# A change to a kernel

A Trainium2 kernel in raw Bass. Each change is traced through the code before it is run; then its result is given, and at the end why.

## The inputs

From the reference program:

~~~python
kernel_name = 'mk_vit_tower_d2_tok_img512_r4_03a5ab'
~~~

The reference program's inputs, by name, type and shape:

~~~text
x: float32 [64, 3, 224, 224]
L0_tok_W_main: float32 [64, 768]
L0_tok_b_main: float32 [64]
L0_tok_W_sx: float32 [16, 768]
L0_tok_b_sx: float32 [16]
L0_tok_W_sy: float32 [16, 768]
L0_tok_b_sy: float32 [16]
L0_tok_ln_g: float32 [128]
L0_tok_ln_b: float32 [128]
L0_attn_A: float32 [128]
L0_attn_B: float32 [128, 128]
L0_attn_C: float32 [128, 128]
L0_attn_D: float32 [128, 128]
L0_attn_Wg: float32 [128, 128]
L0_attn_bias_h: float32 [128]
L0_attn_bias_y: float32 [128]
L0_ffn_W: float32 [7, 160, 160]
L0_ffn_b: float32 [7, 160]
L1_attn_W_ih: float32 [256, 128]
L1_attn_W_hh: float32 [256, 256]
L1_attn_b_ih: float32 [256]
L1_attn_b_hh: float32 [256]
L1_attn_W_out: float32 [128, 256]
L1_attn_b_out: float32 [128]
L1_ffn_W1: float32 [8, 128, 256]
L1_ffn_b1: float32 [8, 256]
L1_ffn_W2: float32 [8, 256, 128]
L1_ffn_b2: float32 [8, 128]
L1_ffn_Wg: float32 [128, 8]
L1_ffn_bg: float32 [8]
~~~

## The kernel

This version passes the check below. Parts that the changes do not touch are left out, as marked.

~~~python
from contextlib import ExitStack
import concourse.bass as bass
import numpy as np
from concourse import mybir
F32 = mybir.dt.float32
BF16 = mybir.dt.bfloat16
U32 = mybir.dt.uint32
I32 = mybir.dt.int32
ALU = mybir.AluOpType
ACT = mybir.ActivationFunctionType
AX = mybir.AxisListType
P = 128
B, SIDE, PATCH = 64, 14, 16
ROW = B * SIDE
HALF = ROW // 2
TILES = ROW // P
KC = 3 * PATCH * PATCH // P
PADDED = B * (SIDE + 1)
GROUP = 4
NE = 8
TOKENS = SIDE * ROW
TS = 256
MT = TS // P
CAP = TOKENS + TS
NTILES = (TOKENS + NE * (TS - 1)) // TS
WIDE = 2 * P + 4
WEXP = 4 * P + 4
NBUF = 8
NFIN = 4
NOWHERE = 60000.0
EPS = 1e-5
HSCALE = float(P) ** -0.5
SPANS = ((0, 4), (4, TILES))
V_TOKB, V_A, V_BH, V_BY, V_BO, NVEC = range(6)
LOOP = (2, 8)
LINKS = 38
POOL_LINKS = 10
PLAN = [
    ["e", "o0"],
    ["finish_tok", "gates0", "o1"],
    ["open0", "gates1"],
    ["open1", "h4", "xp1"],
    ["scan", "d", "project0a"],
    ["h4_add", "project0b", "xp2"],
    ["h4_stats", "y0", "y1"],
    ["h2", "tok_stats", "project0c"],
    ["h2_add", "n1", "z5n", "z5", "xp3"],
    ["h2_stats", "project1a"],
    ["logits"],
    ["pick", "h1_stats", "z3n", "project1b"],
    ["z3", "prefix", "project1c"],
    ["place", "z1n", "xp0"],
]
JOBS = {"e": (("e", 0), ("e", 1), 1), "gates0": (("sigmoid", 0), ("inputs", 0), 1),
        "gates1": (("sigmoid", 1), ("inputs", 1), 1), "o0": (("o", 0), -1), "o1": (("o", 1), -1),
# ... lines 56 to 59 left out
PER_ROW = {"e": 2, "sigmoid": 2, "inputs": 2, "o": 2, "h4": 2, "y": 2, "h2": 2, "d": 2, "z5": 2,
           "logits": 1, "z3": 2, "prefix": 1, "project0": 1, "project1": 1}
GENERAL = 4
class Row:
    def __init__(self, base, off):
        self.base, self.off, self.par = base, off, off % 2
    def valid(self):
        return not isinstance(self.base, int) or 0 <= self.base + self.off < SIDE
    def shift(self, by):
        return Row(self.base, self.off + by)
    def first(self):
        return isinstance(self.base, int) and self.base + self.off == 0
    def early(self):
        return isinstance(self.base, int) and self.base + self.off < 2
    def index(self):
        return self.base + self.off
    def count(self, per_row, n):
        return self.base * per_row + (self.off * per_row + n)
    def pair_count(self, per_row):
        if isinstance(self.base, int):
            return per_row * ((self.base + self.off) // 2 + 1)
        return self.base * (per_row // 2) + per_row * (self.off // 2 + 1)
def bank_turns():
    turns = []
    for name in (name for group in PLAN for name in group if name in JOBS):
        *jobs, off = JOBS[name]
        turns += [(kind, number, off) for kind, number in jobs]
    return turns
def bank_of(kind, job):
    return [t[:2] for t in TURNS].index((kind, job)) % GENERAL
TURNS = bank_turns()
def build(nc, x, w_tok, w_attn, vectors, rows_gb, w_ih, w_hh, w_out, b_rnn, w_gate, b_gate,
          ident, first_ids, triangle, experts, places, out):
    with ExitStack() as ctx:
        def sb(name, shape, dt=F32):
            return ctx.enter_context(nc.sbuf_tensor(name, shape, dt))
        def psum(name):
            return ctx.enter_context(nc.psum_tensor(name, [P, 512], F32))
        def sem(name):
            return ctx.enter_context(nc.semaphore(name))
# ... lines 100 to 103 left out
        a_minus_1 = sb("a_minus_1", [P, 1])
# ... lines 105 to 120 left out
        free = sb("free", [P, NE])
# ... lines 122 to 127 left out
        sh = [sb(f"sh{i}", [P, PADDED]) for i in range(2)]
        tok = [sb(f"tok{i}", [P, ROW]) for i in range(2)]
        tokT = sb("tokT", [P, TILES, P])
        h1 = sb("h1", [P, TILES, P])
        z1 = sb("z1", [P, TILES, P])
        z1f = sb("z1f", [P, ROW])
        gate = sb("gate", [P, ROW])
        inp = sb("inp", [P, ROW])
        first_term = sb("first_term", [P, B])
        hs = [sb(f"hs{i}", [P, ROW]) for i in range(2)]
        ys = sb("ys", [P, ROW])
        h2 = sb("h2", [P, TILES, P])
        h3 = [sb(f"h3_{i}", [P, TILES, P]) for i in range(2)]
        z3 = sb("z3", [P, TILES, P])
        z3f = sb("z3f", [P, ROW])
        hr = [sb(f"hr{i}", [P, SIDE, 2, B]) for i in range(2)]
        hparts = [sb(f"hparts{i}", [P, 3, 2, B], BF16) for i in range(2)]
        rest = sb("rest", [P, 2, B])
# ... lines 146 to 152 left out
        place = sb("place", [P, TILES, NE])
# ... lines 154 to 161 left out
        tilef = {n: sb("tilef_" + n, [1, NTILES]) for n in ("place", "expert", "any")}
        tileu = {n: sb("tileu_" + n, [1, NTILES], U32) for n in ("place", "expert")}
        freeu = sb("freeu", [1, NE], U32)
# ... lines 165 to 168 left out
        after = NBUF * MT * WIDE
        fin = [flat[0][:, after + i * TS:after + (i + 1) * TS].rearrange("p (m f) -> p m f", f=P)
               for i in range(NFIN)]
        after = NBUF * WEXP
# ... lines 173 to 181 left out
        scale = {k: sb("scale_" + k, [P, TILES]) for k in ("tok", "h1", "h2", "h4", "h3")}
# ... lines 183 to 187 left out
        bank = [psum(f"bank{i}") for i in range(GENERAL)]
        pbank = [psum(f"pbank{i}") for i in range(2)]
        rbank = [psum(f"rbank{i}") for i in range(2)]
# ... lines 191 to 196 left out
        did = {p: sem("did_" + p) for p in PER_ROW}
        left = {p: sem("left_" + p) for p in PER_ROW}
        tok_done = sem("tok_done")
        stepped = sem("stepped")
        state_done = sem("state_done")
        part_done = [sem(f"part_done{i}") for i in range(3)]
        split_done = sem("split_done")
        bparts_in = sem("bparts_in")
        xp_done = sem("xp_done")
        v = {n: sem("v_" + n) for n in ("logits", "place")}
        moments_done = {k: sem("moments_" + k) for k in ("tok", "h1", "h2", "h4")}
        scaled = {k: sem("scaled_" + k) for k in ("tok", "h1", "h2", "h4")}
        affine = sem("affine")
        n1_done, z1_done, z3_done, h3_done, z5_done = (
            sem(n + "_done") for n in ("n1", "z1", "z3", "h3", "z5"))
        scattered = [sem("scattered0"), sem("scattered1")]
        tables_done, pads_in = sem("tables_done"), sem("pads_in")
        tile_in = [sem(f"tile_in{i}") for i in range(NBUF)]
        t_z, t_zt, t_h, t_hid, t_hid1, t_y, t_yt, t_o, t_fin = (
            sem("t_" + n) for n in ("z", "zt", "h", "hid", "hid1", "y", "yt", "o", "fin"))
# ... lines 217 to 223 left out
        def wv(i):
            return vec[:, i:i + 1]
        def slot(eng, s, piece, before_step):
            for j, group in enumerate(PLAN):
                if s.valid():
                    before_step(s, j)
                for name in group:
                    piece(s, name)
        def all_slots(eng, piece, step, before=lambda: None, steady=lambda: None):
            for n in range(-4, LOOP[0] + 1):
                slot(eng, Row(0, n), piece, step)
            before()
            with eng.Fori(LOOP[0], LOOP[1] - 1, 2) as base:
                for n in range(2):
                    slot(eng, Row(base, n + 1), piece, step)
                steady()
            for n in range(LOOP[1] + 1, SIDE + 1):
                slot(eng, Row(0, n), piece, step)
        def write_pads(eng, some):
            eng.wait_ge(tables_done, 1)
            for i in range(2):
                eng.wait_ge(scattered[i], 16 * TILES * SIDE // 2)
            for e in some:
                at = eng.value_load(freeu[0:1, e:e + 1], min_val=0, max_val=NE * CAP - TS)
                eng.dma_start(places[bass.ds(at, TS), :].rearrange("(p m) f -> p m f", m=MT),
                              pad[:]).then_inc(pads_in, 16)
        block = ctx.enter_context(nc.Block())
        @block.sync
        def _(sp):
            sp.dma_start(wtok[:], w_tok).then_inc(wtok_in, 16)
            sp.dma_start(xs[0][:], x[0]).then_inc(x_in[0], 16)
            for dst, src in [(wattn, w_attn), (vec, vectors), (gb, rows_gb), (wih, w_ih),
                             (whh, w_hh), (wout, w_out), (brow, b_rnn), (wgate, w_gate),
                             (bgate, b_gate), (eye, ident), (ids, first_ids), (tri32, triangle)]:
                sp.dma_start(dst[:], src).then_inc(weights_in, 16)
            sp.dma_start(xs[1][:], x[1]).then_inc(x_in[1], 16)
            sp.wait_ge(split_done, 1)
# ... lines 261 to 263 left out
            def piece(s, name):
# ... lines 265 to 269 left out
                if name == "finish_tok":
                    f, nxt = s.shift(2), s.shift(3)
                    if f.valid():
# ... lines 273 to 277 left out
                        s_in = shifts_in[f.par]
                        sp.dma_start(dst[64:80, 0:PADDED - 1], mine[80:96, 2:]).then_inc(s_in, 16)
                        sp.dma_start(dst[80:96, :], mine[64:80, 0:PADDED]).then_inc(s_in, 16)
                        below = yp[nxt.par][112:128, 1:] if nxt.valid() else zeros[0:16, :]
                        sp.dma_start(dst[96:112, :], below).then_inc(s_in, 16)
                        if nxt.valid():
                            if not f.first():
                                sp.wait_ge(tok_done, f.count(1, 0))
                            sp.dma_start(sh[nxt.par][112:128, :], mine[96:112, 1:])\
                                .then_inc(shifts_in[nxt.par], 16)
            all_slots(sp, piece, lambda s, j: None)
            write_pads(sp, range(0, NE, 2))
            sp.wait_ge(pads_in, 16 * NE)
            def load(t, i, first):
                if not first:
                    sp.wait_ge(t_fin, t - NBUF + 1)
                at = sp.value_load(tileu["place"][0:1, bass.ds(t, 1)], min_val=0,
                                   max_val=NE * CAP - TS)
                sp.dma_start(rows[i][:], places[bass.ds(at, TS), :].rearrange(
                    "(p m) f -> p m f", m=MT)).then_inc(tile_in[i], 16)
                e = sp.value_load(tileu["expert"][0:1, bass.ds(t, 1)], min_val=0, max_val=NE - 1)
                sp.dma_start(wexp[i][:], experts[bass.ds(e, 1), :, :].rearrange(
                    "e p w -> (e p) w")).then_inc(tile_in[i], 16)
# ... lines 301 to 306 left out
        def _(pe):
            pe.wait_ge(wtok_in, 16)
            def claim(s, name, job):
                t = [turn[:2] for turn in TURNS].index((name, job))
                before = [(s, b) for b in range(t - GENERAL, -1, -GENERAL)]
                before += [(s.shift(-1), b) for b in reversed(range(len(TURNS)))
                           if b % GENERAL == t % GENERAL]
                for at, b in before:
                    p, j, off = TURNS[b]
                    if at.shift(off).valid():
                        pe.wait_ge(left[p], at.shift(off).count(PER_ROW[p], j + 1))
                        break
                return bank[t % GENERAL]
            def transposes(s, r, name, src):
                for c, (a, b) in enumerate(SPANS):
                    dst = claim(s, name, c)
                    for m in range(a, b):
                        ins = pe.transpose(dst[:, (m - a) * P:(m - a + 1) * P], src(m), eye[:])
                    ins.then_inc(did[name], 1)
            def piece(s, name):
# ... lines 327 to 359 left out
                if name in ("y0", "y1") and u.valid():
# ... lines 361 to 366 left out
                    pe.matmul(dst[:, 0:HALF], wattn[:, 2, :],
                              hs[u.par][:, c * HALF:(c + 1) * HALF],
                              start=False, stop=True).then_inc(did["y"], 1)
                if name == "h2" and u.valid():
                    pe.wait_ge(left["y"], u.count(2, 2))
                    transposes(s, u, "h2", lambda m: ys[:, m * P:(m + 1) * P])
                if name == "z3" and u.valid():
                    pe.wait_ge(z3_done, u.count(1, 1))
                    transposes(s, u, "z3", lambda m: z3[:, m, :])
                if name in ("o0", "o1") and w.valid():
                    c = int(name[1])
                    pe.wait_ge(state_done, w.count(SIDE, SIDE))
                    dst = claim(s, "o", c)
                    for k in range(2):
                        states = hr[w.par][:, :, k, c * B // 2:(c + 1) * B // 2]\
                            .rearrange("p j b -> p b j")
                        ins = pe.matmul(dst[:, 0:HALF], wout[:, k, :], states,
                                        start=(k == 0), stop=(k == 1))
                    ins.then_inc(did["o"], 1)
                if name == "h4" and w.valid():
                    pe.wait_ge(left["o"], w.count(2, 2))
                    transposes(s, w, "h4", lambda m: os_[:, m * P:(m + 1) * P])
                if name == "z5" and w.valid():
# ... lines 390 to 399 left out
                if name == "prefix" and w.valid():
# ... lines 401 to 408 left out
                    for m in range(TILES):
                        ins = pe.matmul(dst[:, wide:wide + NE], ones[:],
                                        onehotb[:, m * NE:(m + 1) * NE],
                                        start=False, stop=(m == TILES - 1), skip_group_check=True)
                    ins.then_inc(did[name], 1)
            def inputs_of_group(r, g):
                if not r.valid():
                    return
                j = g * GROUP
                n = min(GROUP, SIDE - j)
                if g == 0:
                    pe.wait_ge(left["z3"], r.count(2, 2))
                last = r.count(SIDE, j - GROUP) if g else r.count(SIDE, -(SIDE % GROUP))
                if g or not r.first():
                    if not (r.first() and g == 1):
                        pe.wait_ge(state_done, last)
                inputs = z3f[:].rearrange("p (b j) -> p j b", j=SIDE)[:, j:j + n, :]
                at = rbank[g % 2][:].rearrange("p (j m b) -> p j m b", m=2, b=B)
                for m in range(2):
                    pe.matmul(at[:, 0:n, m, :], wih[:, m, :], inputs,
                              start=(m == 0), stop=False, skip_group_check=True)
                for m in range(2):
                    ins = pe.matmul(at[:, 0:n, m, :], bparts[:, m * P:(m + 1) * P],
                                    ones3[:, 0:n * B].rearrange("p (j b) -> p j b", b=B),
                                    start=False, stop=True, skip_group_check=True)
                ins.then_inc(xp_done, 1)
            def step(s, j):
                if s.first() and j == 0:
                    return
                base = (j % GROUP) * 2 * B
                for part in range(3):
                    pe.wait_ge(part_done[part], s.count(SIDE, j))
                    for m in range(2):
                        for k in range(2):
                            for other in range(3 - part):
                                ins = pe.matmul(
                                    rbank[j // GROUP % 2][:, base + m * B:base + (m + 1) * B],
                                    whhp[other][:, k, m, :],
                                    hparts[(j + 1) % 2][:, part, k, :],
                                    start=False, stop=True, skip_group_check=True)
                ins.then_inc(stepped, 1)
            all_slots(pe, piece, step)
            def turn(t, i, z, mid, y):
# ... lines 452 to 495 left out
        def _(act):
            act.wait_ge(weights_in, 16 * 12)
            act.wait_ge(zeroed, 1)
            def leave(r, name, job, dst, src, func=ACT.Identity, **kw):
                act.wait_ge(did[name], r.count(PER_ROW[name], job + 1))
                nc.scalar.activation(dst, src, func, **kw).then_inc(left[name], 1)
            def turn_bank(name, job):
                return bank[bank_of(name, job)]
            def leave_transposes(r, name, dst):
                for c, (a, b) in enumerate(SPANS):
                    leave(r, name, c, dst(a, b), turn_bank(name, c)[:, 0:(b - a) * P])
            def normalise(dst, src, key):
                for m in range(TILES):
                    ins = nc.scalar.activation(dst[:, m, 0:P], src[:, m, :], ACT.Identity,
                                               bias=shift[key][:, m:m + 1],
                                               scale=scale[key][:, m:m + 1])
                return ins
            def piece(s, name):
# ... lines 514 to 537 left out
                    c = int(name[1])
                    leave(u, "y", c, ys[:, c * HALF:(c + 1) * HALF],
                          turn_bank("y", c)[:, 0:HALF], bias=byscaled[:, 0:1], scale=HSCALE)
                if name == "n1" and d.valid():
                    if not d.first():
                        act.wait_ge(left["h2"], d.count(2, 0))
                    act.wait_ge(scaled["tok"], d.count(1, 1))
                    normalise(h1, tokT, "tok").then_inc(n1_done, 1)
                if name == "z1n" and d.valid():
                    act.wait_ge(scaled["h1"], d.count(1, 1))
                    if not d.first():
                        act.wait_ge(did["e"], d.count(2, 0))
                    normalise(z1, h1, "h1").then_inc(z1_done, 1)
                if name == "z3n" and u.valid():
                    act.wait_ge(scaled["h2"], u.count(1, 1))
                    if not u.first():
                        act.wait_ge(did["z3"], u.count(2, 0))
                    normalise(z3, h2, "h3").then_inc(z3_done, 1)
                    if not u.early():
                        act.wait_ge(left["h4"], u.count(2, -2))
                    normalise(h3[u.par], h2, "h2").then_inc(h3_done, 1)
                if name == "z5n" and w.valid():
                    act.wait_ge(scaled["h4"], w.count(1, 1))
                    mine = zh[w.par]
                    normalise(mine, mine[:, :, P:2 * P], "h4").then_inc(z5_done, 1)
                if name == "z3" and u.valid():
                    if not u.first():
                        act.wait_ge(xp_done, u.count(4, 0))
                    leave_transposes(u, "z3", lambda a, b: z3f[:, a * P:b * P])
                if name in ("o0", "o1") and w.valid():
# ... lines 568 to 574 left out
            def tile_z(t, n, first):
                act.wait_ge(t_z, t + 1)
                if not first:
                    act.wait_ge(t_h, 2 * (t - 1))
                nc.scalar.activation(zt[n % 2][:], bank[n % 2][:, 0:TS], ACT.Identity)\
                    .then_inc(t_zt, 1)
            def tile_rest(t, i, first):
                act.wait_ge(t_h, 2 * t + 1)
                if not first:
                    act.wait_ge(t_y, t - 1)
                nc.scalar.activation(hid[i % 2][:, 0, :], pbank[0][:, 0:TS], ACT.Relu,
                                     bias=wexp[i][:, 4 * P:4 * P + 1]).then_inc(t_hid, 1)
                act.wait_ge(t_y, t + 1)
                if not first:
                    act.wait_ge(t_o, t - 1)
                nc.scalar.activation(yt[i % 2][:], bank[2 + i % 2][:, 0:TS], ACT.Identity,
                                     bias=wexp[i][:, 4 * P + 2:4 * P + 3]).then_inc(t_yt, 1)
# ... lines 592 to 604 left out
        def _(pool):
            links = [0]
            def link(ins, s):
                links[0] += 1
                ins.then_inc(pool_chain, 1)
                if isinstance(s.base, int):
                    pool.wait_ge(pool_chain, links[0])
                else:
                    pool.wait_ge(pool_chain, (s.base - LOOP[0]) * POOL_LINKS + links[0])
            links_before = [0]
            def steady():
                turns = (LOOP[1] - LOOP[0]) // 2
                assert links[0] - links_before[0] == 2 * POOL_LINKS, links[0] - links_before[0]
                links[0] += (turns - 1) * 2 * POOL_LINKS
            pool.wait_ge(weights_in, 16 * 12)
            pool.wait_ge(consts_done, 1)
            def carry(cell=0, count=carried):
                nc.gpsimd.tensor_tensor(carrier[:, cell:cell + 1], carrier[:, 2:3],
                                        carrier[:, 2:3], ALU.add).then_inc(count, 1)
            def small(dst, a, b, op):
                return nc.gpsimd.tensor_tensor(dst[:], a[:], b[:], op)
            def scale_and_shift(s, r, key):
                pool.wait_ge(moments_done[key], r.count(1, 1))
                link(small(scale[key], veps[key], minus_half, ALU.pow), s)
                small(shift[key], minus_mean[key], scale[key], ALU.mult).then_inc(scaled[key], 1)
            def piece(s, name):
                u, w, d = s.shift(1), s.shift(-1), s.shift(2)
                if name == "tok_stats" and d.valid():
                    scale_and_shift(s, d, "tok")
                if name == "n1" and d.valid():
                    g = gb[:, 0, :].unsqueeze(1).broadcast_to([P, TILES, P])
                    b = gb[:, 1, :].unsqueeze(1).broadcast_to([P, TILES, P])
                    pool.wait_ge(n1_done, d.count(1, 1))
                    nc.gpsimd.tensor_tensor(h1[:], h1[:], g, ALU.mult).then_inc(affine, 1)
                    pool.wait_ge(affine, d.count(2, 1))
                    nc.gpsimd.tensor_tensor(h1[:], h1[:], b, ALU.add).then_inc(affine, 1)
                if name == "h1_stats" and d.valid():
                    scale_and_shift(s, d, "h1")
                if name == "h2_stats" and u.valid():
# ... lines 644 to 647 left out
                    link(nc.gpsimd.tensor_tensor(veps["h3"][:], veps["h3"][:], mv["h2"][:, :, 1],
                                                 ALU.mult), s)
# ... lines 650 to 667 left out
            def tile_out(t, i):
                pool.wait_ge(t_fin, t + 1)
                if not isinstance(t, int) or t:
                    pool.wait_ge(t_carried, t)
                carry(1, t_carried)
                for m in range(MT):
                    nc.gpsimd.indirect_dma_start(
                        out, bass.IndirectOffsetOnAxis(ap=fid[i % NFIN][:, m:m + 1], axis=0),
                        fin[i % NFIN][:, m, :], None, bounds_check=TOKENS - 1,
                        oob_is_err=False).then_inc(out_done[i % NFIN], 16)
# ... lines 678 to 685 left out
        def _(dve):
            links = [0]
            def link(ins, s=Row(0, 0)):
                links[0] += 1
                ins.then_inc(dve_chain, 1)
                if isinstance(s.base, int):
                    dve.wait_ge(dve_chain, links[0])
                else:
                    dve.wait_ge(dve_chain, (s.base - LOOP[0]) * LINKS + links[0])
# ... lines 695 to 729 left out
            def turn_bank(name, job):
                return bank[bank_of(name, job)]
            links_before = [0]
            def steady():
                turns = (LOOP[1] - LOOP[0]) // 2
                assert links[0] - links_before[0] == 2 * LINKS, links[0] - links_before[0]
                links[0] += (turns - 1) * 2 * LINKS
            def moments(s, key, src):
                for m in range(TILES):
                    ins = dve.bn_stats(stats[key][:, m, :], src[:, m, :])
                link(ins, s)
                dve.memset(scratch[:], 0.0).then_inc(scratched, 1)
                for m in range(TILES):
                    ins = dve.bn_aggr(mv[key][:, m, :], stats[key][:, m, :])
                link(ins, s)
                dve.tensor_scalar(minus_mean[key][:], mv[key][:, :, 0], -1.0, None, ALU.mult)
                dve.tensor_scalar(veps[key][:], mv[key][:, :, 1], EPS, None, ALU.add)\
                    .then_inc(moments_done[key], 1)
            def piece(s, name):
                u, w, d = s.shift(1), s.shift(-1), s.shift(2)
                if name == "finish_tok" and d.valid():
                    dve.wait_ge(shifts_in[d.par], d.pair_count(64))
                    dve.wait_ge(left["project1"], d.count(1, 1))
                    if not d.early():
                        dve.wait_ge(did["d"], d.count(2, -2))
                    own = yp[d.par][64:128, 1:].rearrange("p (b j) -> p b j", j=SIDE + 1)
                    other = sh[d.par][64:128, :].rearrange("p (b j) -> p b j", j=SIDE + 1)
                    dve.scalar_tensor_tensor(
                        tok[d.par][64:128, :].rearrange("p (b j) -> p b j", j=SIDE),
                        own[:, :, 0:SIDE], vec[64:128, 0:1], other[:, :, 0:SIDE],
                        ALU.add, ALU.add).then_inc(tok_done, 1)
                if name == "tok_stats" and d.valid():
                    dve.wait_ge(left["d"], d.count(2, 2))
                    moments(s, "tok", tokT)
                if name == "h1_stats" and d.valid():
                    dve.wait_ge(affine, d.count(2, 2))
                    moments(s, "h1", h1)
                if name in ("open0", "open1") and u.valid():
                    c = int(name[4])
                    cols = slice(c * HALF, (c + 1) * HALF)
                    dve.wait_ge(left["sigmoid"], u.count(2, c + 1))
                    link(dve.tensor_scalar(gate[:, cols], gate[:, cols], 0.05, 0.95,
                                           ALU.max, ALU.min), s)
                    dve.wait_ge(did["inputs"], u.count(2, c + 1))
                    dve.scalar_tensor_tensor(inp[:, cols], turn_bank("inputs", c)[:, 0:HALF],
                                             wv(V_BH), gate[:, cols], ALU.add, ALU.mult)\
                        .then_inc(left["inputs"], 1)
                if name == "scan" and u.valid():
                    dve.wait_ge(left["inputs"], u.count(2, 2))
                    link(dve.tensor_scalar(gate[:], gate[:], a_minus_1[:, 0:1], 1.0,
                                           ALU.mult, ALU.add), s)
                    a3 = gate[:].rearrange("p (b j) -> p b j", j=SIDE)
                    b3 = inp[:].rearrange("p (b j) -> p b j", j=SIDE)
                    if not u.first():
                        before = hs[1 - u.par][:].rearrange("p (b j) -> p b j", j=SIDE)
# ... lines 785 to 787 left out
                    link(dve.memset(a3[:, :, 0], 0.0), s)
                    if not u.early():
                        dve.wait_ge(did["y"], u.count(2, -2))
                    dve.tensor_tensor_scan(hs[u.par][:], gate[:], inp[:], 0.0, ALU.mult, ALU.add)\
                        .then_inc(scan_done, 1)
                    dve.wait_ge(scan_done, u.count(1, 1))
                if name == "h2_add" and u.valid():
                    if not u.first():
                        dve.wait_ge(h3_done, u.count(1, 0))
                    for c, (a, b) in enumerate(SPANS):
                        dve.wait_ge(did["h2"], u.count(2, c + 1))
                        dve.tensor_tensor(h2[:, a:b, :], h1[:, a:b, :],
                                          turn_bank("h2", c)[:, 0:(b - a) * P].rearrange(
                                              "p (m f) -> p m f", f=P), ALU.add)\
                            .then_inc(left["h2"], 1)
                if name == "h2_stats" and u.valid():
                    dve.wait_ge(left["h2"], u.count(2, 2))
                    moments(s, "h2", h2)
                if name == "h4_add" and w.valid():
                    mine = zh[w.par]
                    if not w.early():
                        dve.wait_ge(scattered[w.par], w.pair_count(16 * TILES) - 16 * TILES)
                    dve.wait_ge(h3_done, w.count(1, 1))
                    for c, (a, b) in enumerate(SPANS):
                        dve.wait_ge(did["h4"], w.count(2, c + 1))
# ... lines 813 to 841 left out
                if name == "place" and w.valid():
# ... lines 843 to 848 left out
                    dve.tensor_tensor(free[:], free[:], src[:, wide:wide + NE], ALU.add)\
                        .then_inc(left["prefix"], 1)
                    link(dve.tensor_tensor(place[:], place[:], onehot[:], ALU.mult), s)
                    link(dve.tensor_reduce(placef[:], place[:], AX.X, ALU.add), s)
                    if not w.early():
                        dve.wait_ge(scattered[w.par], w.pair_count(16 * TILES) - 16 * TILES)
                    dve.tensor_copy(placeu[w.par][:], placef[:]).then_inc(v["place"], 1)
                    dve.wait_ge(left["prefix"], w.count(1, 1))
            def step(s, j):
                if s.first() and j == 0:
                    dve.wait_ge(xp_done, 1)
                else:
                    dve.wait_ge(stepped, s.count(SIDE, j))
                if j == 0 and not s.early():
                    dve.wait_ge(did["o"], s.count(2, -2))
                base = (j % GROUP) * 2 * B
                state, parts = hr[s.par][:, j, :, :], hparts[j % 2]
                dve.tensor_scalar(state, rbank[j // GROUP % 2][:, base:base + 2 * B].rearrange(
                    "p (m b) -> p m b", b=B), 0.0, None, ALU.max).then_inc(state_done, 1)
                dve.wait_ge(state_done, s.count(SIDE, j + 1))
                dve.tensor_copy(parts[:, 0, :, :], state).then_inc(part_done[0], 1)
                dve.wait_ge(part_done[0], s.count(SIDE, j + 1))
                link(dve.tensor_tensor(rest[:], state, parts[:, 0, :, :], ALU.subtract), s)
                dve.tensor_copy(parts[:, 1, :, :], rest[:]).then_inc(part_done[1], 1)
                dve.wait_ge(part_done[1], s.count(SIDE, j + 1))
                dve.tensor_tensor(parts[:, 2, :, :], rest[:], parts[:, 1, :, :], ALU.subtract)\
                    .then_inc(part_done[2], 1)
            all_slots(dve, piece, step, lambda: links_before.append(links_before.pop() + links[0]),
                      steady)
            count, tiles, ends, starts, one = (row8[n][:] for n in (
                "count", "tiles", "ends", "starts", "one"))
            link(dve.tensor_tensor(count, free[0:1, :], region[0:1, :], ALU.subtract))
            link(dve.tensor_scalar(count, count, float(TS - 1), None, ALU.add))
            link(dve.tensor_copy(row8i[:], count))
            link(dve.tensor_single_scalar(row8i[:], row8i[:], TS.bit_length() - 1,
# ... lines 884 to 888 left out
            def over_tiles(a):
                return a.unsqueeze(1).broadcast_to(wide)
# ... lines 891 to 899 left out
            link(dve.tensor_reduce(tilef["place"][:], b[:], AX.X, ALU.add))
            link(dve.tensor_scalar(count, rank[0:1, :], -1.0, float(NE), ALU.mult, ALU.add))
            link(dve.tensor_tensor(b[:], a[:], over_tiles(count), ALU.mult))
            link(dve.tensor_reduce(tilef["expert"][:], b[:], AX.X, ALU.add))
            link(dve.tensor_scalar(tilef["any"][:], tilef["any"][:], -1.0, 1.0,
                                   ALU.mult, ALU.add))
            link(dve.scalar_tensor_tensor(tilef["place"][:], tilef["any"][:],
                                          free[0:1, NE - 1:NE], tilef["place"][:],
                                          ALU.mult, ALU.add))
            link(dve.tensor_copy(tileu["place"][:], tilef["place"][:]))
            link(dve.tensor_copy(tileu["expert"][:], tilef["expert"][:]))
            dve.tensor_copy(freeu[:], free[0:1, :]).then_inc(tables_done, 1)
            def tile_hidden(t, i, first):
                dve.wait_ge(t_h, 2 * t + 2)
                if not first:
                    dve.wait_ge(t_y, t - 1)
                dve.tensor_scalar(hid[i % 2][:, 1, :], pbank[1][:, 0:TS],
                                  wexp[i][:, 4 * P + 1:4 * P + 2], 0.0, ALU.add, ALU.max)\
                    .then_inc(t_hid1, 1)
            def tile_fin(t, i, first):
                n = i % NFIN
                if first:
                    dve.wait_ge(t_o, t + 1)
                else:
                    dve.wait_ge(out_done[n], first_use(t, n))
                    dve.wait_ge(t_o, t + 1)
                dve.tensor_copy(fid[n][:], rows[i][:, :, 2 * P]).then_inc(t_ids, 1)
                dve.wait_ge(t_ids, t + 1)
                dve.tensor_tensor(fin[n][:], rows[i][:, :, P:2 * P],
                                  rbank[i % 2][:, 0:TS].rearrange("p (m f) -> p m f", f=P),
                                  ALU.add).then_inc(t_fin, 1)
            def first_use(t, n):
                return (t - n) * (16 * MT // NFIN)
# ... lines 933 to 941 left out
def patch_rows(x):
    t = np.asarray(x).reshape(B, 3, SIDE, PATCH, SIDE, PATCH).transpose(2, 1, 3, 5, 0, 4)
    return np.ascontiguousarray(t.reshape(SIDE, KC, P, ROW).transpose(0, 2, 1, 3))
def patch_weights(w_main, w_sx, w_sy):
    d, ds, h = w_main.shape[0], w_sx.shape[0], PATCH // 2
    w = np.zeros((d + 4 * ds, 3, PATCH, PATCH), w_main.dtype)
    w[:d] = w_main.reshape(d, 3, PATCH, PATCH)
    sx, sy = (a.reshape(ds, 3, PATCH, PATCH) for a in (w_sx, w_sy))
    w[d:d + ds, :, :, h:] = sx[:, :, :, :h]
    w[d + ds:d + 2 * ds, :, :, :h] = sx[:, :, :, h:]
    w[d + 2 * ds:d + 3 * ds, :, h:, :] = sy[:, :, :h, :]
    w[d + 3 * ds:, :, :h, :] = sy[:, :, h:, :]
    return np.ascontiguousarray(w.reshape(-1, KC, P).transpose(2, 1, 0))
def kernel(**inputs):
# ... lines 956 to 959 left out
    tok, at, rn, ff = "L0_tok_", "L0_attn_", "L1_attn_", "L1_ffn_"
# ... lines 961 to 987 left out
    args = [nc.dram_tensor(f"in_{k}", t.shape, mybir.dt.from_np(t.dtype),
                           kind="ExternalInput").ap() for k, t in arrays.items()]
    places = nc.dram_tensor("places", (NE * CAP, WIDE), F32, kind="Internal").ap()
    out = nc.dram_tensor("out", (TOKENS, P), F32, kind="ExternalOutput").ap()
# ... lines 992 to 997 left out
~~~

## The check

Each version is built for the chip and then run in the instruction-level simulator with its race detector on. The run must end, and the outputs must be finite and agree with the reference within bounds. A version can fail by a data race, a semaphore race, a deadlock, NaN or inf, wrong values, a read of memory that it has not written, or a refusal by the build. The simulator fills memory that was never written with NaN and refuses most reads of bytes that still belong to an earlier tile.

## Change 1, to the kernel above

~~~diff
--- before.py
+++ after.py
@@ -33,23 +33,23 @@
 SPANS = ((0, 4), (4, TILES))
 V_TOKB, V_A, V_BH, V_BY, V_BO, NVEC = range(6)
 LOOP = (2, 8)
-LINKS = 38
+LINKS = 21
 POOL_LINKS = 10
 PLAN = [
-    ["e", "o0"],
-    ["finish_tok", "gates0", "o1"],
-    ["open0", "gates1"],
-    ["open1", "h4", "xp1"],
-    ["scan", "d", "project0a"],
-    ["h4_add", "project0b", "xp2"],
-    ["h4_stats", "y0", "y1"],
-    ["h2", "tok_stats", "project0c"],
-    ["h2_add", "n1", "z5n", "z5", "xp3"],
-    ["h2_stats", "project1a"],
-    ["logits"],
-    ["pick", "h1_stats", "z3n", "project1b"],
-    ["z3", "prefix", "project1c"],
-    ["place", "z1n", "xp0"],
+    ["e", "xp1"],
+    ["finish_tok", "gates0", "o0", "h3n"],
+    ["open0", "gates1", "o1"],
+    ["open1", "h4", "d"],
+    ["h4_add", "scan", "project0a"],
+    ["tok_stats", "y0", "y1"],
+    ["h4_stats", "h2", "keep0", "project0b"],
+    ["h2_add", "keep1", "xp2", "n1"],
+    ["h2_stats", "project0c", "xp3", "z5n"],
+    ["h1_stats", "project1a"],
+    ["z5", "project1b", "z3n"],
+    ["logits", "project1c"],
+    ["pick", "keep2", "z3"],
+    ["keep3", "xp0", "prefix", "place", "z1n"],
 ]
 JOBS = {"e": (("e", 0), ("e", 1), 1), "gates0": (("sigmoid", 0), ("inputs", 0), 1),
         "gates1": (("sigmoid", 1), ("inputs", 1), 1), "o0": (("o", 0), -1), "o1": (("o", 1), -1),
@@ -88,6 +88,9 @@
 def bank_of(kind, job):
     return [t[:2] for t in TURNS].index((kind, job)) % GENERAL
 TURNS = bank_turns()
+def steps_of(group):
+    first = group // 2 * 2 * GROUP
+    return range(first + group % 2, min(SIDE, first + 2 * GROUP), 2)
 def build(nc, x, w_tok, w_attn, vectors, rows_gb, w_ih, w_hh, w_out, b_rnn, w_gate, b_gate,
           ident, first_ids, triangle, experts, places, out):
     with ExitStack() as ctx:
@@ -128,11 +131,12 @@
         sh = [sb(f"sh{i}", [P, PADDED]) for i in range(2)]
         tok = [sb(f"tok{i}", [P, ROW]) for i in range(2)]
         tokT = sb("tokT", [P, TILES, P])
-        h1 = sb("h1", [P, TILES, P])
+        h1 = [sb(f"h1_{i}", [P, TILES, P]) for i in range(2)]
         z1 = sb("z1", [P, TILES, P])
         z1f = sb("z1f", [P, ROW])
         gate = sb("gate", [P, ROW])
         inp = sb("inp", [P, ROW])
+        decay = sb("decay", [P, ROW])
         first_term = sb("first_term", [P, B])
         hs = [sb(f"hs{i}", [P, ROW]) for i in range(2)]
         ys = sb("ys", [P, ROW])
@@ -198,8 +202,10 @@
         left = {p: sem("left_" + p) for p in PER_ROW}
         tok_done = sem("tok_done")
         stepped = sem("stepped")
-        state_done = sem("state_done")
         part_done = [sem(f"part_done{i}") for i in range(3)]
+        rest_done = sem("rest_done")
+        kept = sem("kept")
+        clipped, decayed = sem("clipped"), sem("decayed")
         split_done = sem("split_done")
         bparts_in = sem("bparts_in")
         xp_done = sem("xp_done")
@@ -210,7 +216,7 @@
         n1_done, z1_done, z3_done, h3_done, z5_done = (
             sem(n + "_done") for n in ("n1", "z1", "z3", "h3", "z5"))
         scattered = [sem("scattered0"), sem("scattered1")]
-        tables_done, pads_in = sem("tables_done"), sem("pads_in")
+        ends_known, tables_done, pads_in = sem("ends_known"), sem("tables_done"), sem("pads_in")
         tile_in = [sem(f"tile_in{i}") for i in range(NBUF)]
         t_z, t_zt, t_h, t_hid, t_hid1, t_y, t_yt, t_o, t_fin = (
             sem("t_" + n) for n in ("z", "zt", "h", "hid", "hid1", "y", "yt", "o", "fin"))
@@ -240,9 +246,7 @@
             for n in range(LOOP[1] + 1, SIDE + 1):
                 slot(eng, Row(0, n), piece, step)
         def write_pads(eng, some):
-            eng.wait_ge(tables_done, 1)
-            for i in range(2):
-                eng.wait_ge(scattered[i], 16 * TILES * SIDE // 2)
+            eng.wait_ge(ends_known, 1)
             for e in some:
                 at = eng.value_load(freeu[0:1, e:e + 1], min_val=0, max_val=NE * CAP - TS)
                 eng.dma_start(places[bass.ds(at, TS), :].rearrange("(p m) f -> p m f", m=MT),
@@ -288,6 +292,9 @@
             all_slots(sp, piece, lambda s, j: None)
             write_pads(sp, range(0, NE, 2))
             sp.wait_ge(pads_in, 16 * NE)
+            for i in range(2):
+                sp.wait_ge(scattered[i], 16 * TILES * SIDE // 2)
+            sp.wait_ge(tables_done, 1)
             def load(t, i, first):
                 if not first:
                     sp.wait_ge(t_fin, t - NBUF + 1)
@@ -375,7 +382,7 @@
                     transposes(s, u, "z3", lambda m: z3[:, m, :])
                 if name in ("o0", "o1") and w.valid():
                     c = int(name[1])
-                    pe.wait_ge(state_done, w.count(SIDE, SIDE))
+                    pe.wait_ge(kept, w.count(4, 4))
                     dst = claim(s, "o", c)
                     for k in range(2):
                         states = hr[w.par][:, :, k, c * B // 2:(c + 1) * B // 2]\
@@ -414,15 +421,13 @@
             def inputs_of_group(r, g):
                 if not r.valid():
                     return
-                j = g * GROUP
-                n = min(GROUP, SIDE - j)
+                steps = steps_of(g)
+                n = len(steps)
                 if g == 0:
                     pe.wait_ge(left["z3"], r.count(2, 2))
-                last = r.count(SIDE, j - GROUP) if g else r.count(SIDE, -(SIDE % GROUP))
-                if g or not r.first():
-                    if not (r.first() and g == 1):
-                        pe.wait_ge(state_done, last)
-                inputs = z3f[:].rearrange("p (b j) -> p j b", j=SIDE)[:, j:j + n, :]
+                if not r.first() or g >= 2:
+                    pe.wait_ge(kept, r.count(4, g - 1))
+                inputs = z3f[:].rearrange("p (b j) -> p j b", j=SIDE)[:, steps[0]:steps[-1] + 1:2, :]
                 at = rbank[g % 2][:].rearrange("p (j m b) -> p j m b", m=2, b=B)
                 for m in range(2):
                     pe.matmul(at[:, 0:n, m, :], wih[:, m, :], inputs,
@@ -435,14 +440,14 @@
             def step(s, j):
                 if s.first() and j == 0:
                     return
-                base = (j % GROUP) * 2 * B
+                base = (j % (2 * GROUP)) // 2 * 2 * B
                 for part in range(3):
                     pe.wait_ge(part_done[part], s.count(SIDE, j))
                     for m in range(2):
                         for k in range(2):
                             for other in range(3 - part):
                                 ins = pe.matmul(
-                                    rbank[j // GROUP % 2][:, base + m * B:base + (m + 1) * B],
+                                    rbank[j % 2][:, base + m * B:base + (m + 1) * B],
                                     whhp[other][:, k, m, :],
                                     hparts[(j + 1) % 2][:, part, k, :],
                                     start=False, stop=True, skip_group_check=True)
@@ -538,24 +543,39 @@
                     c = int(name[1])
                     leave(u, "y", c, ys[:, c * HALF:(c + 1) * HALF],
                           turn_bank("y", c)[:, 0:HALF], bias=byscaled[:, 0:1], scale=HSCALE)
+                if name in ("open0", "open1") and u.valid():
+                    c = int(name[4])
+                    cols = slice(c * HALF, (c + 1) * HALF)
+                    act.wait_ge(clipped, u.count(2, c + 1))
+                    nc.scalar.activation(decay[:, cols], gate[:, cols], ACT.Identity, bias=1.0,
+                                         scale=a_minus_1[:, 0:1]).then_inc(decayed, 1)
+                if name.startswith("keep") and s.valid():
+                    g = int(name[4])
+                    steps = steps_of(g)
+                    act.wait_ge(rest_done, s.count(SIDE, steps[-1] + 1))
+                    if g == 0 and not s.early():
+                        act.wait_ge(did["o"], s.count(2, -2))
+                    nc.scalar.activation(
+                        hr[s.par][:, steps[0]:steps[-1] + 1:2, :, :],
+                        rbank[g % 2][:, 0:len(steps) * 2 * B].rearrange(
+                            "p (j m b) -> p j m b", m=2, b=B), ACT.Relu).then_inc(kept, 1)
                 if name == "n1" and d.valid():
-                    if not d.first():
-                        act.wait_ge(left["h2"], d.count(2, 0))
                     act.wait_ge(scaled["tok"], d.count(1, 1))
-                    normalise(h1, tokT, "tok").then_inc(n1_done, 1)
+                    normalise(h1[d.par], tokT, "tok").then_inc(n1_done, 1)
                 if name == "z1n" and d.valid():
                     act.wait_ge(scaled["h1"], d.count(1, 1))
                     if not d.first():
                         act.wait_ge(did["e"], d.count(2, 0))
-                    normalise(z1, h1, "h1").then_inc(z1_done, 1)
+                    normalise(z1, h1[d.par], "h1").then_inc(z1_done, 1)
                 if name == "z3n" and u.valid():
                     act.wait_ge(scaled["h2"], u.count(1, 1))
                     if not u.first():
                         act.wait_ge(did["z3"], u.count(2, 0))
                     normalise(z3, h2, "h3").then_inc(z3_done, 1)
-                    if not u.early():
-                        act.wait_ge(left["h4"], u.count(2, -2))
-                    normalise(h3[u.par], h2, "h2").then_inc(h3_done, 1)
+                if name == "h3n" and s.valid():
+                    if not s.early():
+                        act.wait_ge(left["h4"], s.count(2, -2))
+                    normalise(h3[s.par], h2, "h2").then_inc(h3_done, 1)
                 if name == "z5n" and w.valid():
                     act.wait_ge(scaled["h4"], w.count(1, 1))
                     mine = zh[w.par]
@@ -635,9 +655,10 @@
                     g = gb[:, 0, :].unsqueeze(1).broadcast_to([P, TILES, P])
                     b = gb[:, 1, :].unsqueeze(1).broadcast_to([P, TILES, P])
                     pool.wait_ge(n1_done, d.count(1, 1))
-                    nc.gpsimd.tensor_tensor(h1[:], h1[:], g, ALU.mult).then_inc(affine, 1)
+                    mine = h1[d.par][:]
+                    nc.gpsimd.tensor_tensor(mine, mine, g, ALU.mult).then_inc(affine, 1)
                     pool.wait_ge(affine, d.count(2, 1))
-                    nc.gpsimd.tensor_tensor(h1[:], h1[:], b, ALU.add).then_inc(affine, 1)
+                    nc.gpsimd.tensor_tensor(mine, mine, b, ALU.add).then_inc(affine, 1)
                 if name == "h1_stats" and d.valid():
                     scale_and_shift(s, d, "h1")
                 if name == "h2_stats" and u.valid():
@@ -763,22 +784,22 @@
                     moments(s, "tok", tokT)
                 if name == "h1_stats" and d.valid():
                     dve.wait_ge(affine, d.count(2, 2))
-                    moments(s, "h1", h1)
+                    moments(s, "h1", h1[d.par])
                 if name in ("open0", "open1") and u.valid():
                     c = int(name[4])
                     cols = slice(c * HALF, (c + 1) * HALF)
                     dve.wait_ge(left["sigmoid"], u.count(2, c + 1))
-                    link(dve.tensor_scalar(gate[:, cols], gate[:, cols], 0.05, 0.95,
-                                           ALU.max, ALU.min), s)
+                    dve.tensor_scalar(gate[:, cols], gate[:, cols], 0.05, 0.95, ALU.max, ALU.min)\
+                        .then_inc(clipped, 1)
+                    dve.wait_ge(clipped, u.count(2, c + 1))
                     dve.wait_ge(did["inputs"], u.count(2, c + 1))
                     dve.scalar_tensor_tensor(inp[:, cols], turn_bank("inputs", c)[:, 0:HALF],
                                              wv(V_BH), gate[:, cols], ALU.add, ALU.mult)\
                         .then_inc(left["inputs"], 1)
                 if name == "scan" and u.valid():
                     dve.wait_ge(left["inputs"], u.count(2, 2))
-                    link(dve.tensor_scalar(gate[:], gate[:], a_minus_1[:, 0:1], 1.0,
-                                           ALU.mult, ALU.add), s)
-                    a3 = gate[:].rearrange("p (b j) -> p b j", j=SIDE)
+                    dve.wait_ge(decayed, u.count(2, 2))
+                    a3 = decay[:].rearrange("p (b j) -> p b j", j=SIDE)
                     b3 = inp[:].rearrange("p (b j) -> p b j", j=SIDE)
                     if not u.first():
                         before = hs[1 - u.par][:].rearrange("p (b j) -> p b j", j=SIDE)
@@ -788,7 +809,7 @@
                     link(dve.memset(a3[:, :, 0], 0.0), s)
                     if not u.early():
                         dve.wait_ge(did["y"], u.count(2, -2))
-                    dve.tensor_tensor_scan(hs[u.par][:], gate[:], inp[:], 0.0, ALU.mult, ALU.add)\
+                    dve.tensor_tensor_scan(hs[u.par][:], decay[:], inp[:], 0.0, ALU.mult, ALU.add)\
                         .then_inc(scan_done, 1)
                     dve.wait_ge(scan_done, u.count(1, 1))
                 if name == "h2_add" and u.valid():
@@ -796,7 +817,7 @@
                         dve.wait_ge(h3_done, u.count(1, 0))
                     for c, (a, b) in enumerate(SPANS):
                         dve.wait_ge(did["h2"], u.count(2, c + 1))
-                        dve.tensor_tensor(h2[:, a:b, :], h1[:, a:b, :],
+                        dve.tensor_tensor(h2[:, a:b, :], h1[u.par][:, a:b, :],
                                           turn_bank("h2", c)[:, 0:(b - a) * P].rearrange(
                                               "p (m f) -> p m f", f=P), ALU.add)\
                             .then_inc(left["h2"], 1)
@@ -859,24 +880,26 @@
                     dve.wait_ge(xp_done, 1)
                 else:
                     dve.wait_ge(stepped, s.count(SIDE, j))
-                if j == 0 and not s.early():
-                    dve.wait_ge(did["o"], s.count(2, -2))
-                base = (j % GROUP) * 2 * B
-                state, parts = hr[s.par][:, j, :, :], hparts[j % 2]
-                dve.tensor_scalar(state, rbank[j // GROUP % 2][:, base:base + 2 * B].rearrange(
-                    "p (m b) -> p m b", b=B), 0.0, None, ALU.max).then_inc(state_done, 1)
-                dve.wait_ge(state_done, s.count(SIDE, j + 1))
-                dve.tensor_copy(parts[:, 0, :, :], state).then_inc(part_done[0], 1)
+                base = (j % (2 * GROUP)) // 2 * 2 * B
+                sums = rbank[j % 2][:, base:base + 2 * B].rearrange(
+                    "p (m b) -> p m b", b=B)
+                parts = hparts[j % 2]
+                dve.tensor_scalar(parts[:, 0, :, :], sums, 0.0, None, ALU.max)\
+                    .then_inc(part_done[0], 1)
                 dve.wait_ge(part_done[0], s.count(SIDE, j + 1))
-                link(dve.tensor_tensor(rest[:], state, parts[:, 0, :, :], ALU.subtract), s)
-                dve.tensor_copy(parts[:, 1, :, :], rest[:]).then_inc(part_done[1], 1)
+                dve.scalar_tensor_tensor(parts[:, 1, :, :], sums, 0.0, parts[:, 0, :, :],
+                                         ALU.max, ALU.subtract).then_inc(part_done[1], 1)
+                dve.scalar_tensor_tensor(rest[:], sums, 0.0, parts[:, 0, :, :],
+                                         ALU.max, ALU.subtract).then_inc(rest_done, 1)
                 dve.wait_ge(part_done[1], s.count(SIDE, j + 1))
+                dve.wait_ge(rest_done, s.count(SIDE, j + 1))
                 dve.tensor_tensor(parts[:, 2, :, :], rest[:], parts[:, 1, :, :], ALU.subtract)\
                     .then_inc(part_done[2], 1)
             all_slots(dve, piece, step, lambda: links_before.append(links_before.pop() + links[0]),
                       steady)
             count, tiles, ends, starts, one = (row8[n][:] for n in (
                 "count", "tiles", "ends", "starts", "one"))
+            dve.tensor_copy(freeu[:], free[0:1, :]).then_inc(ends_known, 1)
             link(dve.tensor_tensor(count, free[0:1, :], region[0:1, :], ALU.subtract))
             link(dve.tensor_scalar(count, count, float(TS - 1), None, ALU.add))
             link(dve.tensor_copy(row8i[:], count))
@@ -907,8 +930,7 @@
                                           free[0:1, NE - 1:NE], tilef["place"][:],
                                           ALU.mult, ALU.add))
             link(dve.tensor_copy(tileu["place"][:], tilef["place"][:]))
-            link(dve.tensor_copy(tileu["expert"][:], tilef["expert"][:]))
-            dve.tensor_copy(freeu[:], free[0:1, :]).then_inc(tables_done, 1)
+            dve.tensor_copy(tileu["expert"][:], tilef["expert"][:]).then_inc(tables_done, 1)
             def tile_hidden(t, i, first):
                 dve.wait_ge(t_h, 2 * t + 2)
                 if not first:
~~~

### Trace

1. The diff, in order.
 - `LINKS` goes from 38 to 21, and `PLAN` is reordered with `keep0..3` and `h3n` added. Banks follow through `TURNS`.
 - `steps_of(group)` is new. `h1` becomes two buffers, `decay` is added.
 - Semaphores: `state_done` is removed; `rest_done`, `kept`, `clipped`, `decayed`, `ends_known` are added.
 - `write_pads` waits only on `ends_known`; SP waits on `scattered` and `tables_done` after the pads.
 - PE: `o` waits on `kept`; `inputs_of_group` and `step` split steps over `rbank` by parity.
 - ACT: `decay`, `keep*` and `h3n` are new; `n1` loses its `left["h2"]` wait. Pool uses `h1[d.par]`.
 - DVE: `clipped`, scan through `decay`, `h1[...]`, a new step body, and `freeu` copied early.

2. Link count. The old steady slot had 38. Removed are 14 (one `rest` link per step), 2 (open0, open1) and 1 (scan): 38 - 17 = 21. Two slots give 42, as `steady` asserts. Pool's printed links are only moved, so 10 stands.

3. `steps_of`: g=0 gives 0,2,4,6; g=1 gives 1,3,5,7; g=2 gives 8,10,12; g=3 gives 9,11,13. The step base is `(j % (2 * GROUP)) // 2 * 2 * B`: j=6 gives column 384, j=8 gives 0, j=13 gives 256 in `rbank[1]`. `inputs_of_group` fills position i with the i-th step of its group, bank g%2. The slice `steps[0]:steps[-1]+1:2` has 4 or 3 entries. All agree.

4. Can PE write a bank that DVE still reads? After `part_done[0]` of step j, PE starts step j+1 in `rbank[(j+1)%2]`, while DVE reads `rbank[j%2]` for part 1 and `rest`. PE step j+2 returns to that bank, but needs `part_done[0]` of j+1, issued after DVE waited for `rest_done` of j. Disjoint banks close it.

5. Refills, row s.
 - xp2 (group 7) waits `kept >= 4s+1`: keep0, which waits `rest_done >= 14s+7`, step 6. PE's step 7 also waited `part_done[1] >= 14s+7`.
 - xp3 (group 8) waits 4s+2: keep1, after step 7.
 - xp0 for row s+1 (group 13) waits 4(s+1)-1 = 4s+3: keep2, after step 12.
 - xp1 in slot s+1 waits 4(s+1): keep3, after step 13. Row 0's g=0 and g=1 wait for none, rightly, since nothing was kept before.
 The piece mapping xp names to rows is left out; the old counts fit xp0 for the next row and the others for the current one.

6. Does a keep collide with PE or DVE? keep0 reads `rbank[0]`; PE is in step 7 (`rbank[1]`) and then blocked at xp2 until `kept`. DVE needs `stepped` for step 8. keep1 reads `rbank[1]` while step 8 uses `rbank[0]`; xp3 waits. keep2 and keep3 repeat this. At the end, slot 14's `o0` waits `kept >= 56`, so keep3 of row 13 finishes before later PE use. No shared bank is open.

7. First matmuls. xp has `start=(m == 0)` on its first matmul only, so the bank's bits clear once; the Trainium skill's PSUM page says later matmuls overwrite clear columns and add where set. The group's previous sums were kept first. Steps accumulate afterwards.

8. DVE step operands. Each `scalar_tensor_tensor` has one PSUM tensor (`sums`) and one SBUF tensor (`parts[:, 0]`), legal under the PSUM page's limit of one PSUM input. `parts[0]` is awaited before both; `parts[1]` and `rest` before the last subtract. Is `rest` overwritten early? Step j+1 waits `stepped` = 14s+j+1, whose matmuls waited `part_done[2]` of step j. Closed. `hparts[j%2]` was read by the matmuls of step j+1-2 = j-1, already finished by `stepped`.

9. `hr`. ACT writes at keep0 after `did["o"] >= 2s-2`, rows up to s-2 read. PE's `o` for row s-1 waits `kept >= 4s`. The DVE wait removed has moved to the new writer.

10. `h1`. n1 in slot s writes parity of s+2, last read by h2_add of row s (slot s-1). Is the removed wait missed? ACT's z3n in slot s-1 waits `scaled["h2"] >= s+1`, whose moments came after DVE waited `left["h2"]`. h2_add in slot s reads the other parity, and its data was awaited by h1_stats through `affine` in slot s-1.

11. `h3n` now runs in slot s for row s. `h2` and its scale survive: h2_add for s+1 waits `h3_done >= s+1`, and the new h2 statistics follow it. z3n waited for `scaled["h2"]` on ACT in slot s-1. `h3[s.par]` waits `left["h4"] >= 2s-2`. h4_add of row s-1 waits `h3_done >= s`. No wait points forward.

12. `decay`. ACT waits `clipped >= 2u+c+1`, then writes; scan waits `decayed >= 2u+2` before a3 is read or cleared. The next row's first `clipped` is issued after DVE waited `scan_done`, so the scan has finished. `a_minus_1` has its writer in lines left out; it precedes DVE's clips, and DVE itself used it in the passing code. `bias=1.0` is a constant bias; an ACTIVATE takes immediate or pointer bias, per the ScalarE page.

13. Deadlock by banks? JOBS is partly left out, so exact turn numbers are not all settled. On a plausible list: o1 waits inputs0 left by DVE open0, which needs ACT gates0 and PE's inputs0, both earlier. d waits inputs1 left at open1, group 3; PE issued gates1 in group 2. y waits h4_add of group 4. ACT's open0 stands before its gates1 and waits only DVE's clip of gates0 data. keep waits name DVE steps at or before their own group. z3 (group 12) waits xp_done of xp3 (group 8); xp0 comes after z3. No cycle appears.

14. The pads. `free` is final: `place` waits `left["prefix"]` for row 13. `freeu` is then copied and `ends_known` rises. Pads go to rows from the final end of each expert, scatters to rows below it, and a region has TOKENS+TS rows, so they do not meet. All loads on SP still wait `pads_in`, both `scattered` and `tables_done`. The writer of `pad` is left out; its early use is a residual risk. DVE's tile tables remain guarded.

15. Space. `h1` and `decay` add 2 x 3584 = 7168 bytes per partition; the total cannot be formed. Semaphores grow by four.

16. Weighing. The riskiest access is ACT reading `rbank` beside PE and DVE; `pe.wait_ge(kept, r.count(4, g - 1))` with the `rest_done` wait closes it. Second is the pad overlap, closed by disjoint rows. No fault follows from the printed lines, so a pass is forecast.

Verdict before the run: it passes the check (chance of passing: 80 in 100).

### Result

The version passed the check.

## Why change 1 passed

A near version failed with a data race:

~~~text
PsumBankConflict: PSUM bank conflict (core 0): PE WRITE(rbank0) and the earlier DVE READ(rbank0) both use PSUM bank 6, partitions 0-31, and nothing orders them: the earlier instruction is DVE instruction #201 and engine PE is only synchronized with DVE instructions through #199.
[cut]
~~~

From that version to this one (the hunks that bear on the fault; 2 others are left out):

~~~diff
--- before.py
+++ after.py
@@ -89,4 +89,7 @@
     return [t[:2] for t in TURNS].index((kind, job)) % GENERAL
 TURNS = bank_turns()
+def steps_of(group):
+    first = group // 2 * 2 * GROUP
+    return range(first + group % 2, min(SIDE, first + 2 * GROUP), 2)
 def build(nc, x, w_tok, w_attn, vectors, rows_gb, w_ih, w_hh, w_out, b_rnn, w_gate, b_gate,
           ident, first_ids, triangle, experts, places, out):
@@ -419,11 +422,11 @@
                 if not r.valid():
                     return
-                j = g * GROUP
-                n = min(GROUP, SIDE - j)
+                steps = steps_of(g)
+                n = len(steps)
                 if g == 0:
                     pe.wait_ge(left["z3"], r.count(2, 2))
                 if not r.first() or g >= 2:
                     pe.wait_ge(kept, r.count(4, g - 1))
-                inputs = z3f[:].rearrange("p (b j) -> p j b", j=SIDE)[:, j:j + n, :]
+                inputs = z3f[:].rearrange("p (b j) -> p j b", j=SIDE)[:, steps[0]:steps[-1] + 1:2, :]
                 at = rbank[g % 2][:].rearrange("p (j m b) -> p j m b", m=2, b=B)
                 for m in range(2):
@@ -438,5 +441,5 @@
                 if s.first() and j == 0:
                     return
-                base = (j % GROUP) * 2 * B
+                base = (j % (2 * GROUP)) // 2 * 2 * B
                 for part in range(3):
                     pe.wait_ge(part_done[part], s.count(SIDE, j))
@@ -445,5 +448,5 @@
                             for other in range(3 - part):
                                 ins = pe.matmul(
-                                    rbank[j // GROUP % 2][:, base + m * B:base + (m + 1) * B],
+                                    rbank[j % 2][:, base + m * B:base + (m + 1) * B],
                                     whhp[other][:, k, m, :],
                                     hparts[(j + 1) % 2][:, part, k, :],
@@ -549,12 +552,12 @@
                 if name.startswith("keep") and s.valid():
                     g = int(name[4])
-                    n = min(GROUP, SIDE - g * GROUP)
-                    act.wait_ge(stepped, s.count(SIDE, g * GROUP + n - 1))
+                    steps = steps_of(g)
+                    act.wait_ge(rest_done, s.count(SIDE, steps[-1] + 1))
                     if g == 0 and not s.early():
                         act.wait_ge(did["o"], s.count(2, -2))
                     nc.scalar.activation(
-                        hr[s.par][:, g * GROUP:g * GROUP + n, :, :],
-                        rbank[g % 2][:, 0:n * 2 * B].rearrange("p (j m b) -> p j m b", m=2, b=B),
-                        ACT.Relu).then_inc(kept, 1)
+                        hr[s.par][:, steps[0]:steps[-1] + 1:2, :, :],
+                        rbank[g % 2][:, 0:len(steps) * 2 * B].rearrange(
+                            "p (j m b) -> p j m b", m=2, b=B), ACT.Relu).then_inc(kept, 1)
                 if name == "n1" and d.valid():
                     act.wait_ge(scaled["tok"], d.count(1, 1))
@@ -878,6 +881,6 @@
                 else:
                     dve.wait_ge(stepped, s.count(SIDE, j))
-                base = (j % GROUP) * 2 * B
-                sums = rbank[j // GROUP % 2][:, base:base + 2 * B].rearrange(
+                base = (j % (2 * GROUP)) // 2 * 2 * B
+                sums = rbank[j % 2][:, base:base + 2 * B].rearrange(
                     "p (m b) -> p m b", b=B)
                 parts = hparts[j % 2]
~~~

The place most easily broken is the new DVE step. It reads `sums` in PSUM three times, and the first read already releases PE through `.then_inc(part_done[0], 1)`. PE's next step then writes while the reads for `parts[:, 1, :, :]` and `rest[:]` may still run.

What keeps this right is `rbank[j % 2]` in both PE's and DVE's `step`: step j+1 writes the other bank. PE returns to the first bank at step j+2, which waits for `part_done[0]` of step j+1. DVE issues that increment only after `dve.wait_ge(rest_done, s.count(SIDE, j + 1))` of step j, so all three reads are over.

The near version used `rbank[j // GROUP % 2]`, so neighbouring steps mostly shared a bank. Its message names a PE write and a DVE read of rbank0, with PE synchronized only through #199 while the read is #201. Likely #199 is the `part_done[0]` writer and #201 a later read of `sums`; the message does not name the lines. Disjoint columns would not help: by the Trainium skill's PSUM page, two engines on one bank and quadrant at once collide.

The new layout also needs refills by parity. `steps_of` supplies it, and `pe.wait_ge(kept, r.count(4, g - 1))` holds each refill until ACT's keep has read the bank.

The trace in hindsight. The forecast was right. Step 4 decided it: it found the bank alternation, which is what the near version lacked, and the `rest_done` wait behind the return to a bank. Steps 5 and 6 closed the refills and the keeps. Step 16 ranked ACT's read of `rbank` as riskiest, though the near run failed on DVE's reads. The xp mapping in step 5, the turn order in step 13 and the writers of `a_minus_1` (step 12) and `pad` (step 14) rested on left-out lines. The pass settles, for the simulator, the doubts about pads, space and a deadlock; timing on a chip was not run.

To carry over. When a release semaphore stays on the first of several PSUM reads, check that the released engine's next write goes to another bank, and that its return to the first bank waits for the last read.
